# A change to a kernel

A Trainium2 kernel in Tile for eight cores. Each change is traced through the code before it is run; then its result is given, and at the end why.

## The inputs

From the reference program:

~~~python
kernel_name = 'mk_sandwich_d1_jaxref_r8_7c907a'
~~~

The reference program's inputs, by name, type and shape, before any split over the cores:

~~~text
L0_attn_x: bfloat16 [16, 512, 128]
L0_attn_w_qkv: bfloat16 [384, 128]
L0_attn_b_qkv: bfloat16 [384]
L0_attn_w_lepe: bfloat16 [128, 1, 3]
L0_attn_b_lepe: bfloat16 [128]
L0_ffn_gate_w: bfloat16 [8, 128]
L0_ffn_gate_b: bfloat16 [8]
L0_ffn_w1: bfloat16 [8, 256, 128]
L0_ffn_b1: bfloat16 [8, 256]
L0_ffn_w3: bfloat16 [8, 256, 128]
L0_ffn_b3: bfloat16 [8, 256]
L0_ffn_w2: bfloat16 [8, 128, 128]
L0_ffn_b2: bfloat16 [8, 128]
L0_ffn_sw1: bfloat16 [256, 128]
L0_ffn_sb1: bfloat16 [256]
L0_ffn_sw3: bfloat16 [256, 128]
L0_ffn_sb3: bfloat16 [256]
L0_ffn_sw2: bfloat16 [128, 128]
L0_ffn_sb2: bfloat16 [128]
~~~

## The kernel

This version passes the check below. Lines that stand in the diff are not repeated here, as marked.

~~~python
import contextlib
import numpy as np
import ml_dtypes
# ... lines 4 to 12 stand in the diff
    P = 128
    ident = np.eye(P, dtype=np.float32)
    swap = np.zeros((P, P), np.float32)
    for c in range(P):
        swap[c, c ^ 1] = 1.0
    c = np.arange(P)
    m = (c % 8) // 2
    freq = np.exp((2 * m).astype(np.float32) * np.float32(-np.log(10000.0) / 8))
    col = np.arange(512)
    tok = 2 * (col % 256) + col // 256
    ang = tok.astype(np.float32)[None, :] * freq[:, None].astype(np.float32)
    cos = np.cos(ang)
    sin = np.sin(ang) * np.where(c % 2 == 0, -1.0, 1.0)[:, None]
    mask = np.stack([((c % 64) // 8 == i).astype(np.float32) for i in range(8)], 1)
    cws = np.zeros((P, 8, 128), np.float32)
    for e in range(8):
# ... lines 29 to 35 stand in the diff
        o += v.shape[1]
    return np.concatenate(list(parts.values()), 1).astype(ml_dtypes.bfloat16), off
def kernel(tc, ins, outs):
    nc = tc.nc
    V, S, G, T = nc.vector, nc.scalar, nc.gpsimd, nc.tensor
    out = outs[0]
    x = ins["L0_attn_x"]
    cdata, coff = _consts()
    cdram = nc.inline_tensor(cdata, name="kconsts")
    es = contextlib.ExitStack()
    cp = es.enter_context(tc.sbuf_pool(name="cp", bufs=1))
    wp = es.enter_context(tc.sbuf_pool(name="wp", bufs=2))
    pS = es.enter_context(tc.psum_pool(name="pS", bufs=2))
    pU = es.enter_context(tc.psum_pool(name="pU", bufs=1))
    pM = es.enter_context(tc.psum_pool(name="pM", bufs=3))
    def bc(ap, n):
        return ap.unsqueeze(len(ap.shape)).broadcast_to(list(ap.shape) + [n])
    xt = cp.tile([128, 2, 2, 2, 128], BF, name="xt")
    xv = x[:, :, :].rearrange("b (h p t) c -> b h p t c", h=2, t=2)
    K = cp.tile([128, cdata.shape[1]], BF, name="K")
    n1, n2 = coff["cos"][0], coff["cws"][0]
    wq = cp.tile([128, 3, 128], BF, name="wq")
    bq = cp.tile([128, 3], BF, name="bq")
    wl = cp.tile([128, 3], BF, name="wl")
    bl = cp.tile([1, 128], BF, name="bl")
# ... lines 61 to 67 stand in the diff
    nc.sync.dma_start(out=bl[:], in_=ins["L0_attn_b_lepe"][:].rearrange("(o c) -> o c", o=1))
    for h in range(2):
        nc.sync.dma_start(out=xt[:, 1, h], in_=xv[1, h])
    wn = cp.tile([128, 9, 2, 2, 128], BF, name="wn")
    bn = cp.tile([128, 9, 2, 2], BF, name="bn")
    for k, nm in enumerate(("w1", "w3")):
        nc.sync.dma_start(out=wn[:, 0:8, k, :, :],
                          in_=ins["L0_ffn_" + nm][:, :, :].rearrange("e (f s) d -> f e s d", s=2))
        nc.sync.dma_start(out=wn[:, 8, k, :, :],
                          in_=ins["L0_ffn_s" + nm][:, :].rearrange("(f s) d -> f s d", s=2))
    for k, nm in enumerate(("b1", "b3")):
        nc.sync.dma_start(out=bn[:, 0:8, k, :], in_=ins["L0_ffn_" + nm][:, :].rearrange("e (f s) -> f e s", s=2))
        nc.sync.dma_start(out=bn[:, 8, k, :], in_=ins["L0_ffn_s" + nm][:].rearrange("(f s) -> f s", s=2))
    w2n = cp.tile([128, 9, 128], BF, name="w2n")
    nc.sync.dma_start(out=w2n[:, 0:8, :], in_=ins["L0_ffn_w2"][:, :, :].rearrange("e d f -> d e f"))
    nc.sync.dma_start(out=w2n[:, 8, :], in_=ins["L0_ffn_sw2"][:, :])
    nc.sync.dma_start(out=K[:, n2:], in_=cdram[:, n2:])
    gwn = cp.tile([8, 128], BF, name="gwn")
    nc.sync.dma_start(out=gwn[:], in_=ins["L0_ffn_gate_w"][:, :])
    gb = cp.tile([128, 8], BF, name="gb")
    nc.sync.dma_start(out=gb[:], in_=ins["L0_ffn_gate_b"][:].partition_broadcast(128))
    b2a = cp.tile([9, 128], BF, name="b2a")
    nc.sync.dma_start(out=b2a[0:8, :], in_=ins["L0_ffn_b2"][:, :])
    nc.sync.dma_start(out=b2a[8:9, :], in_=ins["L0_ffn_sb2"][:].rearrange("(o f) -> o f", o=1))
    def C(k, lo=0, hi=None):
        o, n = coff[k]
        return K[:, o + lo:o + (n if hi is None else hi)]
    epsc = cp.tile([128, 1], F32, name="epsc")
# ... lines 96 to 101 stand in the diff
    V.memset(xn[:, :, :, :, 127:128], 1.0)
    xnT = cp.tile([128, 2, 2, 258], BF, name="xnT")
    V.memset(xnT[:, :, :, 0:1], 0.0)
    V.memset(xnT[:, :, :, 257:258], 0.0)
    Va = cp.tile([128, 2, 4, 16, 9], BF, name="Va")
    V.memset(Va[:, :, :, :, 8:9], 1.0)
    xTs = [cp.tile([128, 2, 128], BF, name="xTs%d" % i) for i in range(2)]
    for i in range(2):
        V.memset(xTs[i][96:128], 1.0)
    def rstd_pool(st, n):
        r = wp.tile([128, n], F32, name="rp%d" % n)
        G.tensor_scalar(out=r[:], in0=st[:, :, 1], scalar1=1e-5, scalar2=1.0, op0=OP.add, op1=OP.mult)
        G.tensor_tensor(out=r[:], in0=r[:], in1=mh[:, :n], op=OP.pow)
        return r
    def rstd_act(st, n):
        r = wp.tile([128, n], F32, name="ra%d" % n)
        S.activation(r[:], st[:, :, 1], A.Sqrt, bias=epsc[:])
        V.reciprocal(out=r[:], in_=r[:])
        return r
    WQ = cp.tile([128, 6, 128], BF, name="WQ")
    wqp = cp.tile([128, 3, 128], BF, name="wqp")
# ... lines 123 to 128 stand in the diff
        G.tensor_copy(out=wqp[:, 2, 127:128], in_=bq[:, 2:3])
        p = pM.tile([128, 3, 128], BF, name="pmt", tag="pm")
# ... lines 131 to 137 stand in the diff
            G.tensor_scalar(out=dg[:, t, :], in0=C("ident"), scalar1=w3[:, t:t + 1], scalar2=1.0, op0=OP.mult,
                            op1=OP.mult)
        p = pM.tile([128, 3, 128], F32, name="pm", tag="pm")
        for t in range(3):
            T.matmul(p[:, t, :], lhsT=wqp[:, 2, :], rhs=dg[:, t, :], start=True, stop=(t != 1))
            if t == 1:
                T.matmul(p[:, t, :], lhsT=C("e127")[0:1, :], rhs=bl[:], start=False, stop=True)
        V.tensor_copy(out=WQ[:, 3:6, :], in_=p[:])
# ... lines 146 to 159 stand in the diff
        yield
        p = pM.tile([128, 2, 128], BF, name="pmt", tag="pm")
        for t in range(2):
            T.transpose(out=p[:, t, :], in_=xn[:, b, h, t, :], identity=C("ident"))
        V.tensor_copy(out=xnT[:, b, :, 1 + 128 * h:129 + 128 * h], in_=p[:])
        yield
        rhs = xnT[:, b, :, 1 + 128 * h:129 + 128 * h]
        cs, sn = (C(k).rearrange("p (t q) -> p t q", t=2)[:, :, sl] for k in ("cos", "sin"))
        f = {}
        for s in (1, 0):
            p = pM.tile([128, 2, 128], F32, name="pm", tag="pm")
# ... lines 171 to 179 stand in the diff
            f1 = wp.tile([128, 2, 128], BF, name="f1")
# ... lines 181 to 234 stand in the diff
    gT = cp.tile([128, 8], BF, name="gT")
    wnp = cp.tile([128, 9, 4, 128], BF, name="wnp")
    def ffn_weights():
        for e in range(9):
            w = wn[:, e].rearrange("p k s d -> p (k s) d")
            G.tensor_tensor(out=wnp[:, e, :, 0:127], in0=w[:, :, 0:127], in1=bc(w[:, :, 127], 127), op=OP.subtract)
            G.tensor_copy(out=wnp[:, e, :, 127], in_=bn[:, e].rearrange("p k s -> p (k s)"))
            p = pM.tile([128, 4, 128], BF, name="pmt", tag="pm")
            for q in range(4):
                T.transpose(out=p[:, q, :], in_=wnp[:, e, q, :], identity=C("ident"))
            V.tensor_copy(out=WF[:, e], in_=p[:])
            yield
        for lo, hi in ((0, 5), (5, 9)):
            p = pM.tile([128, 5, 128], BF, name="pmt", tag="pm")
            for e in range(lo, hi):
                T.transpose(out=p[:, e - lo, :], in_=w2n[:, e, :], identity=C("ident"))
            V.tensor_copy(out=W2[:, lo:hi, :], in_=p[:, :hi - lo, :])
            yield
        p = pM.tile([128, 8], BF, name="pmt", tag="pm")
        T.transpose(out=p[:], in_=gwn[:], identity=C("ident")[0:8, 0:8])
# ... lines 255 to 406 stand in the diff
            if not da:
                da = next(a, "end") == "end"
# ... lines 409 to 422 stand in the diff
~~~

## The check

Each version is built for the chip and then run in the instruction-level simulator with its race detector on. The run must end, and the outputs must be finite and agree with the reference within bounds. A version can fail by a data race, a semaphore race, a deadlock, NaN or inf, wrong values, a read of memory that it has not written, or a refusal by the build. The simulator fills memory that was never written with NaN and refuses most reads of bytes that still belong to an earlier tile. Tile gives a tile its slot at its first write; tiles of one tag take their slots in the order in which the code first writes them, while other ready work may be reordered; a deadlock over slots is found when the kernel is built.

## Change 1, to the kernel above

~~~diff
--- before.py
+++ after.py
@@ -4,9 +4,12 @@
 from concourse import mybir
 BF = mybir.dt.bfloat16
 F32 = mybir.dt.float32
+I32 = mybir.dt.int32
 A = mybir.ActivationFunctionType
 OP = mybir.AluOpType
 AX = mybir.AxisListType
+SCALE = float(1.0 / np.sqrt(8.0))
+SAFE_BOUND = 64.0 / SCALE
 def input_shard_spec():
     return {"L0_attn_x": (("core_a", "core_b", "hbm"), None, None)}
 def _consts():
@@ -29,7 +32,8 @@
         cws[e, e, :] = 1.0
     e127 = np.zeros((P, 128), np.float32)
     e127[0, 127] = 1.0
-    parts = dict(ident=ident, swap=swap, mask=mask, e127=e127, cos=cos, sin=sin, cws=cws.reshape(P, 1024))
+    hblk = (c[:, None] // 8 == c[None, :] // 8).astype(np.float32)
+    parts = dict(ident=ident, swap=swap, mask=mask, e127=e127, hblk=hblk, cos=cos, sin=sin, cws=cws.reshape(P, 1024))
     off, o = {}, 0
     for k, v in parts.items():
         off[k] = (o, v.shape[1])
@@ -61,7 +65,7 @@
     nc.sync.dma_start(out=xt[:, 0, 0], in_=xv[0, 0])
     nc.scalar.dma_start(out=wq[:], in_=ins["L0_attn_w_qkv"][:, :].rearrange("(s p) c -> p s c", p=128))
     nc.sync.dma_start(out=xt[:, 0, 1], in_=xv[0, 1])
-    nc.gpsimd.dma_start(out=bq[:], in_=ins["L0_attn_b_qkv"][:].rearrange("(s p) -> p s", p=128))
+    nc.scalar.dma_start(out=bq[:], in_=ins["L0_attn_b_qkv"][:].rearrange("(s p) -> p s", p=128))
     nc.sync.dma_start(out=K[:, :n1], in_=cdram[:, :n1])
     nc.sync.dma_start(out=K[:, n1:n2], in_=cdram[:, n1:n2])
     nc.sync.dma_start(out=wl[:], in_=ins["L0_attn_w_lepe"][:, :, :].rearrange("c o k -> c (o k)"))
@@ -96,6 +100,12 @@
     neg1 = cp.tile([128, 1], F32, name="neg1")
     V.memset(epsc[:], 1e-5)
     V.memset(neg1[:], -1.0)
+    ones = cp.tile([128, 256], BF, name="ones")
+    V.memset(ones[:], 1.0)
+    UP, PO = {}, {}
+    chunks = [(0, 0, (0, 1)), (0, 1, (0, 1)), (1, 0, (0, 1)), (1, 1, (0, 1))]
+    NACT = (0, 2, 4, 6, 8)
+    WARM = 20
     mh = cp.tile([128, 8], F32, name="mh")
     V.memset(mh[:], -0.5)
     xn = cp.tile([128, 2, 2, 2, 128], BF, name="xn")
@@ -123,6 +133,9 @@
     msk = cp.tile([128, 8], F32, name="msk")
     w3 = cp.tile([128, 6], F32, name="w3")
     dg = cp.tile([128, 3, 128], BF, name="dg")
+    safe = cp.tile([128, 1], F32, name="safe")
+    unsafe = cp.tile([1, 1], I32, name="unsafe")
+    a1s = cp.tile([128, 4, 2, 128], BF, name="a1s")
     def attn_weights():
         G.tensor_tensor(out=wqp[:, :, 0:127], in0=wq[:, :, 0:127], in1=bc(wq[:, :, 127], 127), op=OP.subtract)
         G.tensor_scalar(out=wqp[:, 0:2, 127], in0=bq[:, 0:2], scalar1=1.0, scalar2=1.0, op0=OP.add, op1=OP.mult)
@@ -131,7 +144,27 @@
         for s in range(3):
             T.transpose(out=p[:, s, :], in_=wqp[:, s, :], identity=C("ident"))
         S.activation(WQ[:, 0:3, :], p[:], A.Copy)
-        G.tensor_copy(out=msk[:], in_=C("mask"))
+    def bound_scores():
+        ssq = cp.tile([128, 2], F32, name="ssq")
+        junk = cp.tile([128, 128], BF, name="junk")
+        for s in range(2):
+            S.activation(junk[:], wq[:, s, :], A.Square, accum_out=ssq[:, s:s + 1])
+        bsq = cp.tile([128, 2], F32, name="bsq")
+        G.tensor_tensor(out=bsq[:], in0=bq[:, 0:2], in1=bq[:, 0:2], op=OP.mult)
+        ssb = cp.tile([128, 2], BF, name="ssb")
+        G.tensor_tensor(out=ssb[:], in0=bsq[:], in1=ssq[:], op=OP.add)
+        p = pM.tile([128, 2], F32, name="pm", tag="pm")
+        T.matmul(p[:], lhsT=C("hblk"), rhs=ssb[:], start=True, stop=True)
+        S.activation(ssq[:], p[:], A.Sqrt, scale=130.5)
+        G.tensor_scalar(out=ssq[:], in0=ssq[:], scalar1=2.85, scalar2=1.0, op0=OP.add, op1=OP.mult)
+        G.tensor_tensor(out=ssq[:, 0:1], in0=ssq[:, 0:1], in1=ssq[:, 1:2], op=OP.mult)
+        bad = cp.tile([128, 1], BF, name="bad")
+        G.tensor_scalar(out=bad[:], in0=ssq[:, 0:1], scalar1=SAFE_BOUND, scalar2=1.0, op0=OP.is_gt, op1=OP.mult)
+        p = pM.tile([128, 1], F32, name="pm", tag="pm")
+        T.matmul(p[:], lhsT=ones[:, 0:128], rhs=bad[:], start=True, stop=True)
+        V.tensor_scalar(out=safe[:], in0=p[:], scalar1=0.5, scalar2=None, op0=OP.is_lt)
+        V.tensor_scalar(out=unsafe[:], in0=p[0:1, :], scalar1=0.5, scalar2=None, op0=OP.is_gt)
+        G.tensor_scalar(out=msk[:], in0=C("mask"), scalar1=safe[:, 0:1], scalar2=1.0, op0=OP.mult, op1=OP.mult)
     def lepe_weights():
         G.tensor_copy(out=w3[:, 0:3], in_=wl[:])
         for t in range(3):
@@ -146,14 +179,14 @@
         yield
     Qr = cp.tile([128, 2, 2, 256], BF, name="Qr")
     Km = cp.tile([128, 2, 8, 2, 256], BF, name="Km")
-    def front(b, h, use_act):
+    def front(b, h, mode, Qd=None, Kd=None, Vd=None):
         sl = slice(128 * h, 128 * h + 128)
         st6 = wp.tile([128, 2, 6], F32, name="st6")
         st = wp.tile([128, 2, 2], F32, name="st")
         for t in range(2):
             V.bn_stats(out=st6[:, t, :], in_=xt[:, b, h, t, :])
             V.bn_aggr(out=st[:, t, :], in_=st6[:, t, :])
-        r = rstd_act(st, 2) if use_act else rstd_pool(st, 2)
+        r = rstd_act(st, 2) if mode == "first" else rstd_pool(st, 2)
         for t in range(2):
             V.tensor_scalar(out=xn[:, b, h, t, 0:127], in0=xt[:, b, h, t, 0:127], scalar1=st[:, t, 0:1],
                             scalar2=r[:, t:t + 1], op0=OP.subtract, op1=OP.mult)
@@ -171,9 +204,9 @@
             T.matmul(p[:], lhsT=WQ[:, s, :], rhs=rhs, start=True, stop=True)
             ex = wp.tile([128, 2, 128], BF, name="ex")
             S.activation(ex[:], p[:], A.Exp, bias=neg1[:])
-            f[s] = wp.tile([128, 2, 128], BF, name="f")
+            f[s] = wp.tile([128, 2, 128], BF, name="f%d" % s)
             V.scalar_tensor_tensor(out=f[s][:], in0=ex[:], scalar=1.0, in1=p[:], op0=OP.min, op1=OP.max)
-        yield
+            yield
         for s in (1, 0):
             p2 = pM.tile([128, 2, 128], F32, name="pm", tag="pm")
             T.matmul(p2[:], lhsT=C("swap"), rhs=f[s][:], start=True, stop=True)
@@ -181,54 +214,106 @@
             V.tensor_tensor(out=f1[:], in0=f[s][:], in1=cs, op=OP.mult)
             f2 = wp.tile([128, 2, 128], BF, name="f2")
             V.tensor_tensor(out=f2[:], in0=p2[:], in1=sn, op=OP.mult)
-            if s == 1:
+            if s == 0:
+                V.tensor_tensor(out=Qr[:, b, :, sl] if Qd is None else Qd[:, b, :, sl], in0=f1[:], in1=f2[:],
+                                op=OP.add)
+            elif Kd is not None:
+                V.tensor_tensor(out=Kd[:, b, :, sl], in0=f1[:], in1=f2[:], op=OP.add)
+            else:
                 kr = wp.tile([128, 2, 128], BF, name="kr")
                 V.tensor_tensor(out=kr[:], in0=f1[:], in1=f2[:], op=OP.add)
                 for i in range(8):
-                    if i < 2:
-                        V.tensor_scalar(out=Km[:, b, i, :, sl], in0=kr[:], scalar1=msk[:, i:i + 1], scalar2=None,
-                                        op0=OP.mult)
+                    o = Km[:, b, i, :, sl]
+                    if i < 4:
+                        V.tensor_scalar(out=o, in0=kr[:], scalar1=msk[:, i:i + 1], scalar2=None, op0=OP.mult)
+                    elif mode == "first" and i >= 6:
+                        S.activation(o, kr[:], A.Copy, scale=msk[:, i:i + 1])
                     else:
-                        G.tensor_scalar(out=Km[:, b, i, :, sl], in0=kr[:], scalar1=msk[:, i:i + 1], scalar2=1.0,
-                                        op0=OP.mult, op1=OP.mult)
-            else:
-                V.tensor_tensor(out=Qr[:, b, :, sl], in0=f1[:], in1=f2[:], op=OP.add)
+                        G.tensor_scalar(out=o, in0=kr[:], scalar1=msk[:, i:i + 1], scalar2=1.0, op0=OP.mult,
+                                        op1=OP.mult)
             yield
         p = pM.tile([128, 2, 128], F32, name="pm", tag="pm")
         for t in range(2):
             T.matmul(p[:, t, :], lhsT=xnT[:, b, t, 1 + 128 * h:129 + 128 * h], rhs=WQ[:, 2, :], start=True, stop=True)
-        V.tensor_copy(out=Va[:, b, 2 * h:2 * h + 2, :, 0:8], in_=p[:].rearrange("p t (n d) -> p t n d", d=8))
-        yield
-    UP = {}
-    def attention(b, h):
+        pv = p[:].rearrange("p t (n d) -> p t n d", d=8)
+        if Vd is None:
+            V.tensor_scalar(out=Va[:, b, 2 * h:2 * h + 2, :, 0:8], in0=pv, scalar1=safe[:, 0:1], scalar2=None,
+                            op0=OP.mult)
+        else:
+            V.tensor_copy(out=Vd[:, b, 2 * h:2 * h + 2, :, :], in_=pv)
+        yield
+    def guarded_attention():
+        Q2 = cp.tile([128, 2, 2, 256], BF, name="Q2")
+        K2 = cp.tile([128, 2, 2, 256], BF, name="K2")
+        V2 = cp.tile([128, 2, 4, 16, 8], BF, name="V2")
+        for b in range(2):
+            for h in range(2):
+                drain(front(b, h, "slow", Q2, K2, V2))
+        mk = wp.tile([128, 8], F32, name="mk", bufs=1)
+        V.tensor_copy(out=mk[:], in_=C("mask"))
+        for b in range(2):
+            for i in range(8):
+                km = wp.tile([128, 2, 256], BF, name="km")
+                V.tensor_scalar(out=km[:], in0=K2[:, b], scalar1=mk[:, i:i + 1], scalar2=None, op0=OP.mult)
+                for tt in range(2):
+                    rows = slice(64 * tt, 64 * tt + 64)
+                    hd = 8 * tt + i
+                    for ch in range(4):
+                        h, t = ch // 2, ch % 2
+                        s = pM.tile([128, 512], F32, name="pm", tag="pm")
+                        T.matmul(s[:], lhsT=Q2[rows, b, t, 128 * h:128 * h + 128],
+                                 rhs=km[rows].rearrange("p t q -> p (t q)"), start=True, stop=True,
+                                 tile_position=(64 * tt, 0))
+                        nm = wp.tile([128, 2], F32, name="nm")
+                        V.tensor_reduce(out=nm[:, 0:1], in_=s[:], axis=AX.X, op=OP.max)
+                        V.tensor_scalar(out=nm[:, 0:1], in0=nm[:, 0:1], scalar1=-SCALE, scalar2=None, op0=OP.mult)
+                        e = wp.tile([128, 512], BF, name="es")
+                        S.activation(e[:], s[:], A.Exp, scale=SCALE, bias=nm[:, 0:1], accum_out=nm[:, 1:2])
+                        V.reciprocal(out=nm[:, 1:2], in_=nm[:, 1:2])
+                        pt = pM.tile([128, 4, 128], BF, name="pmt", tag="pm")
+                        for j in range(4):
+                            T.transpose(out=pt[:, j, :], in_=e[:, 128 * j:128 * j + 128], identity=C("ident"))
+                        eT = wp.tile([128, 4, 128], BF, name="eT")
+                        V.tensor_copy(out=eT[:], in_=pt[:])
+                        u = pM.tile([128, 8], F32, name="pm", tag="pm")
+                        for j in range(4):
+                            T.matmul(u[:], lhsT=eT[:, j, :], rhs=V2[:, b, 2 * (j % 2) + j // 2, hd, :],
+                                     start=(j == 0), stop=(j == 3))
+                        V.tensor_scalar(out=a1s[:, 2 * b + h, t, 8 * hd:8 * hd + 8], in0=u[:], scalar1=nm[:, 1:2],
+                                        scalar2=None, op0=OP.mult)
+    def attention(cid):
+        b, h, ts = chunks[cid]
+        nt = len(ts)
+        gn = 4 // nt
         sl = slice(128 * h, 128 * h + 128)
         U = pU.tile([128, 2, 16, 9], F32, name="U")
-        for ii in range(4):
+        n, total = 0, 16 * nt * 4
+        for ii in range(8 // gn):
             for kt in range(4):
                 kh, ktt = kt // 2, kt % 2
-                s = pS.tile([128, 2, 2, 2, 128], F32, name="s")
-                for gp in range(2):
+                s = pS.tile([128, 2, gn, nt, 128], F32, name="s")
+                for g in range(gn):
                     for tt in range(2):
                         rows = slice(64 * tt, 64 * tt + 64)
-                        T.matmul(s[:, tt, gp], lhsT=Km[rows, b, 2 * ii + gp, ktt, 128 * kh:128 * kh + 128],
-                                 rhs=Qr[rows, b, :, sl], start=True, stop=True, tile_position=(64 * tt, 0))
-                e = wp.tile([128, 2, 2, 2, 128], BF, name="e", bufs=3)
-                S.activation(e[:], s[:], A.Exp, scale=float(1.0 / np.sqrt(8.0)))
+                        T.matmul(s[:, tt, g], lhsT=Km[rows, b, gn * ii + g, ktt, 128 * kh:128 * kh + 128],
+                                 rhs=Qr[rows, b, ts[0]:ts[0] + nt, sl], start=True, stop=True,
+                                 tile_position=(64 * tt, 0))
+                e = wp.tile([128, 2, gn, nt, 128], BF, name="e", bufs=4)
+                S.activation(e[:], s[:], A.Exp, scale=SCALE)
                 for tt in range(2):
-                    for gp in range(2):
-                        hd = 8 * tt + 2 * ii + gp
-                        for t in range(2):
-                            first = (ii, kt, tt, gp, t) == (0, 0, 0, 0, 0)
-                            last = (ii, kt, tt, gp, t) == (3, 3, 1, 1, 1)
-                            T.matmul(U[:, t, hd, :], lhsT=e[:, tt, gp, t, :], rhs=Va[:, b, kt, hd, :],
-                                     start=first, stop=last)
+                    for g in range(gn):
+                        hd = 8 * tt + gn * ii + g
+                        for t in range(nt):
+                            T.matmul(U[:, t, hd, :], lhsT=e[:, tt, g, t, :], rhs=Va[:, b, kt, hd, :],
+                                     start=(n == 0), stop=(n == total - 1))
+                            n += 1
                 yield
-        rd = wp.tile([128, 2, 16], F32, name="rd")
-        V.reciprocal(out=rd[:], in_=U[:, :, :, 8])
-        a1 = wp.tile([128, 2, 128], F32, name="a1")
-        V.tensor_tensor(out=a1[:].rearrange("p t (n d) -> p t n d", d=8), in0=U[:, :, :, 0:8], in1=bc(rd[:], 8),
+        rd = wp.tile([128, nt, 16], F32, name="rd")
+        V.reciprocal(out=rd[:], in_=U[:, 0:nt, :, 8])
+        a1 = wp.tile([128, nt, 128], F32, name="a1")
+        V.tensor_tensor(out=a1[:].rearrange("p t (n d) -> p t n d", d=8), in0=U[:, 0:nt, :, 0:8], in1=bc(rd[:], 8),
                         op=OP.mult)
-        UP[b, h] = a1
+        UP[cid] = a1
         yield
     WF = cp.tile([128, 9, 4, 128], BF, name="WF")
     W2 = cp.tile([128, 9, 128], BF, name="W2")
@@ -255,152 +340,184 @@
         V.tensor_copy(out=gT[:], in_=p[:])
         yield
     mine = cp.tile([128, 4, 2, 128], BF, name="mine")
-    def post(b, h, tail):
-        ci = 2 * b + h
-        a1 = UP[b, h]
-        p = pM.tile([128, 2, 128], F32, name="pm", tag="pm")
-        for t in range(2):
+    def post(cid):
+        b, h, ts = chunks[cid]
+        nt = len(ts)
+        a1 = UP[cid]
+        p = pM.tile([128, nt, 128], F32, name="pm", tag="pm")
+        for j, t in enumerate(ts):
             o = 1 + 128 * h
             prv = xnT[:, b, 1, o - 1:o + 127] if t == 0 else xnT[:, b, 0, o:o + 128]
             nxt = xnT[:, b, 1, o:o + 128] if t == 0 else xnT[:, b, 0, o + 1:o + 129]
             for tap, l in enumerate((prv, xnT[:, b, t, o:o + 128], nxt)):
-                T.matmul(p[:, t, :], lhsT=l, rhs=WQ[:, 3 + tap, :], start=(tap == 0), stop=(tap == 2))
+                T.matmul(p[:, j, :], lhsT=l, rhs=WQ[:, 3 + tap, :], start=(tap == 0), stop=False)
+            T.matmul(p[:, j, :], lhsT=C("ident"), rhs=a1s[:, 2 * b + h, t, :], start=False, stop=True)
         V.tensor_tensor(out=a1[:], in0=a1[:], in1=p[:], op=OP.add)
-        st6 = wp.tile([128, 2, 6], F32, name="st6b")
-        st = wp.tile([128, 2, 2], F32, name="stb")
-        for t in range(2):
+        yield
+        st6 = wp.tile([128, nt, 6], F32, name="st6b")
+        st = wp.tile([128, nt, 2], F32, name="stb")
+        for t in range(nt):
             V.bn_stats(out=st6[:, t, :], in_=a1[:, t, :])
             V.bn_aggr(out=st[:, t, :], in_=st6[:, t, :])
-        r = rstd_pool(st, 2)
-        yield
-        x2 = wp.tile([128, 2, 128], F32, name="x2")
-        for t in range(2):
+        r = rstd_pool(st, nt)
+        yield
+        x2 = wp.tile([128, nt, 128], F32, name="x2")
+        for t in range(nt):
             V.tensor_scalar(out=a1[:, t, :], in0=a1[:, t, :], scalar1=st[:, t, 0:1], scalar2=r[:, t:t + 1],
                             op0=OP.subtract, op1=OP.mult)
-        V.tensor_tensor(out=x2[:], in0=a1[:], in1=xt[:, b, h], op=OP.add)
-        st6 = wp.tile([128, 2, 6], F32, name="st6b")
-        st = wp.tile([128, 2, 2], F32, name="stb")
-        for t in range(2):
+        V.tensor_tensor(out=x2[:], in0=a1[:], in1=xt[:, b, h, ts[0]:ts[0] + nt], op=OP.add)
+        yield
+        st6 = wp.tile([128, nt, 6], F32, name="st6b")
+        st = wp.tile([128, nt, 2], F32, name="stb")
+        for t in range(nt):
             V.bn_stats(out=st6[:, t, :], in_=x2[:, t, :])
             V.bn_aggr(out=st[:, t, :], in_=st6[:, t, :])
-        r = rstd_pool(st, 2)
-        yield
-        x2n = wp.tile([128, 2, 128], BF, name="x2n")
-        for t in range(2):
+        r = rstd_pool(st, nt)
+        yield
+        x2n = wp.tile([128, nt, 128], BF, name="x2n")
+        for t in range(nt):
             V.tensor_scalar(out=x2n[:, t, :], in0=x2[:, t, :], scalar1=st[:, t, 0:1], scalar2=r[:, t:t + 1],
                             op0=OP.subtract, op1=OP.mult)
-        p = pM.tile([128, 2, 128], BF, name="pmt", tag="pm")
-        for t in range(2):
+        p = pM.tile([128, nt, 128], BF, name="pmt", tag="pm")
+        for t in range(nt):
             T.transpose(out=p[:, t, :], in_=x2n[:, t, :], identity=C("ident"))
-        xB = xTs[ci % 2]
-        V.tensor_copy(out=xB[0:127], in_=p[0:127])
-        xT = wp.tile([128, 2, 128], BF, name="xT")
+        xB = xTs[cid % 2]
+        V.tensor_copy(out=xB[0:127, 0:nt], in_=p[0:127])
+        xT = wp.tile([128, nt, 128], BF, name="xT")
         V.tensor_copy(out=xT[:], in_=p[:])
         yield
-        p = pM.tile([128, 2, 8], F32, name="pm", tag="pm")
-        for t in range(2):
+        p = pM.tile([128, nt, 8], F32, name="pm", tag="pm")
+        for t in range(nt):
             T.matmul(p[:, t, :], lhsT=xT[:, t, :], rhs=gT[:], start=True, stop=True)
-        mx = wp.tile([128, 2], F32, name="mx")
+        mx = wp.tile([128, nt], F32, name="mx")
         V.tensor_reduce(out=mx[:], in_=p[:], axis=AX.X, op=OP.max)
-        lg = wp.tile([128, 2, 8], F32, name="lg")
+        lg = wp.tile([128, nt, 8], F32, name="lg")
         V.tensor_tensor(out=lg[:], in0=p[:], in1=bc(mx[:], 8), op=OP.subtract)
         S.activation(lg[:], lg[:], A.Exp)
-        sm = wp.tile([128, 2], F32, name="sm")
+        yield
+        sm = wp.tile([128, nt], F32, name="sm")
         V.tensor_reduce(out=sm[:], in_=lg[:], axis=AX.X, op=OP.add)
         V.reciprocal(out=sm[:], in_=sm[:])
         V.tensor_tensor(out=lg[:], in0=lg[:], in1=bc(sm[:], 8), op=OP.mult)
-        bi = wp.tile([128, 2, 8], F32, name="bi")
-        V.tensor_tensor(out=bi[:], in0=lg[:], in1=gb[:].unsqueeze(1).broadcast_to([128, 2, 8]), op=OP.add)
-        tp = wp.tile([128, 2, 8], F32, name="tp")
-        for t in range(2):
+        bi = wp.tile([128, nt, 8], F32, name="bi")
+        V.tensor_tensor(out=bi[:], in0=lg[:], in1=gb[:].unsqueeze(1).broadcast_to([128, nt, 8]), op=OP.add)
+        tp = wp.tile([128, nt, 8], F32, name="tp")
+        for t in range(nt):
             V.max(out=tp[:, t, :], in_=bi[:, t, :])
         V.tensor_tensor(out=bi[:], in0=bi[:], in1=bc(tp[:, :, 1], 8), op=OP.is_ge)
-        cw = wp.tile([128, 2, 9], BF, name="cw")
+        cw = wp.tile([128, nt, 9], BF, name="cw")
         V.memset(cw[:, :, 8:9], 1.0)
         V.tensor_tensor(out=cw[:, :, 0:8], in0=lg[:], in1=bi[:], op=OP.mult)
-        p = pM.tile([9, 2, 128], BF, name="pmt", tag="pm")
-        for t in range(2):
+        yield
+        p = pM.tile([9, nt, 128], BF, name="pmt", tag="pm")
+        for t in range(nt):
             T.transpose(out=p[:, t, :], in_=cw[:, t, :], identity=C("ident"))
-        cwT = wp.tile([9, 256], BF, name="cwT")
+        cwT = wp.tile([9, nt * 128], BF, name="cwT")
         V.tensor_copy(out=cwT[:], in_=p[:].rearrange("p a b -> p (a b)"))
-        yield
-        act = wp.tile([128, 9, 256], BF, name="act")
-        for pr in (4, 0, 1, 2, 3):
-            es_ = (2 * pr, 2 * pr + 1) if pr < 4 else (8,)
-            n = len(es_)
-            hp = wp.tile([128, 2, 2, 256], BF, name="hp")
-            for k, e in enumerate(es_):
-                h1 = pM.tile([128, 2, 256], F32, name="pm", tag="pm")
-                for s in range(2):
-                    T.matmul(h1[:, s, :], lhsT=WF[:, e, s, :], rhs=xB[:], start=True, stop=True)
-                h3 = pM.tile([128, 2, 256], F32, name="pm", tag="pm")
-                for s in range(2):
-                    T.matmul(h3[:, s, :], lhsT=WF[:, e, 2 + s, :], rhs=xB[:], start=True, stop=True)
-                h1c = wp.tile([128, 2, 256], BF, name="h1c")
-                if tail or e % 2 == 0:
+        PO[cid] = (x2, xB, cwT)
+        yield
+    def ffn(cid, nact):
+        b, h, ts = chunks[cid]
+        nt = len(ts)
+        x2, xB, cwT = PO[cid]
+        n = 128 * nt
+        un = 2 // nt
+        act = wp.tile([128, 9, n], BF, name="act")
+        units = [(8,)] + [tuple(range(un * u, un * u + un)) for u in range(8 // un)]
+        groups = [units[0:1]] + [units[1 + 2 * g:3 + 2 * g] for g in range(len(units) // 2)]
+        un_i = 0
+        for gi, grp in enumerate(groups):
+            el = [e for u in grp for e in u]
+            ne = len(el)
+            hp = wp.tile([128, 2, 4 // nt, n], BF, name="hp")
+            k = 0
+            for u in grp:
+                m = len(u)
+                h1 = pM.tile([128, 2, m, n], F32, name="pm", tag="pm")
+                for j, e in enumerate(u):
+                    for s in range(2):
+                        T.matmul(h1[:, s, j, :], lhsT=WF[:, e, s, :], rhs=xB[:, 0:nt], start=True, stop=True)
+                h3 = pM.tile([128, 2, m, n], F32, name="pm", tag="pm")
+                for j, e in enumerate(u):
+                    for s in range(2):
+                        T.matmul(h3[:, s, j, :], lhsT=WF[:, e, 2 + s, :], rhs=xB[:, 0:nt], start=True, stop=True)
+                h1c = wp.tile([128, 2, m, n], BF, name="h1c")
+                if un_i % 9 in nact:
                     S.activation(h1c[:], h1[:], A.Copy)
                 else:
                     V.tensor_copy(out=h1c[:], in_=h1[:])
-                V.tensor_tensor(out=hp[:, :, k, :], in0=h3[:], in1=h1c[:], op=OP.mult)
-                if k + 1 < n:
-                    yield
-            gl = wp.tile([128, 2, 256], BF, name="gl")
-            V.tensor_scalar(out=gl[:, :n], in0=hp[:, 0, :n], scalar1=7.0, scalar2=None, op0=OP.min)
-            th = wp.tile([128, 2, 256], BF, name="th")
-            S.activation(th[:, :n], gl[:, :n], A.Tanh, scale=0.851)
-            ll = wp.tile([128, 2, 256], BF, name="ll")
-            V.tensor_scalar(out=ll[:, :n], in0=hp[:, 1, :n], scalar1=-7.0, scalar2=7.0, op0=OP.max, op1=OP.min)
-            if pr < 4:
-                cwp = pM.tile([128, 2, 256], F32, name="pm", tag="pm")
-                for k, e in enumerate(es_):
+                un_i += 1
+                V.tensor_tensor(out=hp[:, :, k:k + m, :], in0=h3[:], in1=h1c[:], op=OP.mult)
+                k += m
+                yield
+            gl = wp.tile([128, 4 // nt, n], BF, name="gl")
+            V.tensor_scalar(out=gl[:, :ne], in0=hp[:, 0, :ne], scalar1=7.0, scalar2=None, op0=OP.min)
+            th = wp.tile([128, 4 // nt, n], BF, name="th")
+            S.activation(th[:, :ne], gl[:, :ne], A.Tanh, scale=0.851)
+            ll = wp.tile([128, 4 // nt, n], BF, name="ll")
+            V.tensor_scalar(out=ll[:, :ne], in0=hp[:, 1, :ne], scalar1=-7.0, scalar2=7.0, op0=OP.max, op1=OP.min)
+            if gi:
+                cwp = pM.tile([128, 4 // nt, n], F32, name="pm", tag="pm")
+                for k, e in enumerate(el):
                     T.matmul(cwp[:, k, :], lhsT=C("cws")[0:9, 128 * e:128 * e + 128], rhs=cwT[:], start=True, stop=True)
                 V.scalar_tensor_tensor(out=ll[:], in0=ll[:], scalar=1.0, in1=cwp[:], op0=OP.add, op1=OP.mult)
             else:
-                V.tensor_scalar(out=ll[:, :n], in0=ll[:, :n], scalar1=1.0, scalar2=None, op0=OP.add)
-            G.tensor_scalar(out=th[:, :n], in0=th[:, :n], scalar1=0.5, scalar2=0.5, op0=OP.mult, op1=OP.add)
-            G.tensor_tensor(out=th[:, :n], in0=th[:, :n], in1=gl[:, :n], op=OP.mult)
-            V.tensor_tensor(out=act[:, 2 * pr:2 * pr + n, :], in0=ll[:, :n], in1=th[:, :n], op=OP.mult)
+                V.tensor_scalar(out=ll[:, :ne], in0=ll[:, :ne], scalar1=1.0, scalar2=None, op0=OP.add)
+            G.tensor_scalar(out=th[:, :ne], in0=th[:, :ne], scalar1=0.5, scalar2=0.5, op0=OP.mult, op1=OP.add)
+            G.tensor_tensor(out=th[:, :ne], in0=th[:, :ne], in1=gl[:, :ne], op=OP.mult)
+            e0 = el[0]
+            V.tensor_tensor(out=act[:, e0:e0 + ne, :], in0=ll[:, :ne], in1=th[:, :ne], op=OP.mult)
             yield
-        p = pM.tile([128, 2, 128], F32, name="pm", tag="pm")
-        for t in range(2):
+        p = pM.tile([128, nt, 128], F32, name="pm", tag="pm")
+        for t in range(nt):
             T.matmul(p[:, t, :], lhsT=cwT[:, 128 * t:128 * t + 128], rhs=b2a[:], start=True, stop=False)
             for e in (8, 0, 1, 2, 3, 4, 5, 6, 7):
                 T.matmul(p[:, t, :], lhsT=act[:, e, 128 * t:128 * t + 128], rhs=W2[:, e, :], start=False, stop=(e == 7))
-        st6 = wp.tile([128, 2, 6], F32, name="st6b")
-        st = wp.tile([128, 2, 2], F32, name="stb")
-        for t in range(2):
+        st6 = wp.tile([128, nt, 6], F32, name="st6b")
+        st = wp.tile([128, nt, 2], F32, name="stb")
+        for t in range(nt):
             V.bn_stats(out=st6[:, t, :], in_=p[:, t, :])
             V.bn_aggr(out=st[:, t, :], in_=st6[:, t, :])
-        r = rstd_pool(st, 2)
-        y = wp.tile([128, 2, 128], F32, name="y")
-        for t in range(2):
+        r = rstd_pool(st, nt)
+        y = wp.tile([128, nt, 128], F32, name="y")
+        for t in range(nt):
             V.tensor_scalar(out=y[:, t, :], in0=p[:, t, :], scalar1=st[:, t, 0:1], scalar2=r[:, t:t + 1],
                             op0=OP.subtract, op1=OP.mult)
-        V.tensor_tensor(out=mine[:, ci], in0=x2[:], in1=y[:], op=OP.add)
-        send(ci)
+        V.tensor_tensor(out=mine[:, 2 * b + h, ts[0]:ts[0] + nt], in0=x2[:], in1=y[:], op=OP.add)
+        send(cid)
         yield
     every = cp.tile([128, 4, 8, 256], BF, name="every")
-    def send(ci):
-        cc.remote_dma_broadcast_einops(every[:, ci], mine[:, ci].rearrange("p t c -> p (t c)"),
-                                       remote_sem=cc.sems[ci], repeat="R p f -> S p R f")
-    def store(ci):
-        b, h = ci // 2, ci % 2
-        cc.wait_inc(cc.sems[ci], 16, acquire=[every[:, ci]])
-        nc.sync.dma_start(out=out[:, :, :].rearrange("(r b) (h p t) c -> b h p r (t c)", b=2, h=2, t=2)[b, h],
-                          in_=every[:, ci])
+    def send(cid):
+        b, h, ts = chunks[cid]
+        lo, hi = 128 * ts[0], 128 * (ts[-1] + 1)
+        ci = 2 * b + h
+        cc.remote_dma_broadcast_einops(every[:, ci, :, lo:hi], mine[:, ci, ts[0]:ts[-1] + 1].rearrange("p t c -> p (t c)"),
+                                       remote_sem=cc.sems[cid], repeat="R p f -> S p R f")
+    def store(cid):
+        b, h, ts = chunks[cid]
+        ci = 2 * b + h
+        cc.wait_inc(cc.sems[cid], 16, acquire=[every[:, ci]])
+        ov = out[:, :, :].rearrange("(r b) (h p t) c -> b h p r t c", b=2, h=2, t=2)[b, h]
+        ev = every[:, ci].rearrange("p r (t c) -> p r t c", t=2)
+        if len(ts) == 2:
+            nc.sync.dma_start(out=ov.rearrange("p r t c -> p r (t c)"), in_=every[:, ci])
+        else:
+            nc.sync.dma_start(out=ov[:, :, ts[0]], in_=ev[:, :, ts[0]])
     def drain(g):
         for _ in g:
             pass
-    def weave(main, side, every=1):
-        done = False
-        for n, _ in enumerate(main):
-            if not done and n % every == 0:
+    def weave(main, side, ratio):
+        done, acc = False, 0.0
+        for _ in main:
+            acc += ratio
+            while acc >= 1.0 and not done:
+                acc -= 1.0
                 done = next(side, "end") == "end"
         if not done:
             drain(side)
     def chain(*gs):
         for g in gs:
-            yield from g
+            yield from (g() if callable(g) else g)
     def par(a, b):
         da = db = False
         while not (da and db):
@@ -409,14 +526,24 @@
             if not db:
                 db = next(b, "end") == "end"
             yield
-    with tc.collective(replica_groups=[list(range(8))], shared_outs=[every[:]], sems=4) as cc:
+    with tc.collective(replica_groups=[list(range(8))], shared_outs=[every[:]], sems=len(chunks)) as cc:
+        G.memset(a1s[:], 0.0)
+        pw = pU.tile([128, 2, 16, 9], F32, name="U")
+        for _ in range(WARM):
+            T.matmul(pw[:].rearrange("p t n d -> p (t n d)")[:, 0:256], lhsT=ones[:, 0:128], rhs=ones[:, 0:256],
+                     start=True, stop=True)
         attn_weights()
-        drain(par(front(0, 0, True), front(0, 1, True)))
-        weave(attention(0, 0), chain(lepe_weights(), front(1, 0, False), front(1, 1, False), ffn_weights()))
-        weave(attention(0, 1), post(0, 0, False))
-        weave(attention(1, 0), post(0, 1, False))
-        weave(attention(1, 1), post(1, 0, False))
-        drain(post(1, 1, True))
-        for ci in range(4):
-            store(ci)
+        bound_scores()
+        drain(par(front(0, 0, "first"), front(0, 1, "first")))
+        bad = nc.values_load(unsafe[0:1, 0:1], min_val=0, max_val=1, skip_runtime_bounds_check_because="0 or 1")
+        with tc.If(bad == 1, preferred_fallthrough_block=False):
+            guarded_attention()
+        weave(attention(0), chain(lepe_weights(), front(1, 0, ""), front(1, 1, ""), ffn_weights()), 2.0)
+        full = lambda c: chain(post(c), lambda: ffn(c, NACT))
+        weave(attention(1), full(0), 1.6)
+        weave(attention(2), full(1), 1.6)
+        weave(attention(3), full(2), 1.6)
+        drain(chain(post(3), lambda: ffn(3, range(9))))
+        for c in range(len(chunks)):
+            store(c)
     es.close()
~~~

### Trace

1. Hunks in order.
 - Header: `I32`, `SCALE`, `SAFE_BOUND = 64.0 / SCALE`.
 - `_consts`: a 128-column `hblk` goes in before `cos`.
 - DMA: `bq` moves from the gpsimd queue to the scalar queue.
 - Setup: `ones`, `chunks` (four, each with both t), `NACT`, `WARM`.
 - Weights: `safe`, `unsafe`, `a1s`; new `bound_scores`, with two `pm` tiles; `msk` is now written there.
 - `front`: a `mode`; `f[s]` is renamed from "f" to "f%d" % s; the yield moves into that loop; Km is split over V, S and G; `Va` is scaled by `safe`.
 - New `guarded_attention`, with tags `mk`, `km`, `nm`, `es`, `eT`.
 - `attention`: takes chunk, `gn`, `nt`; tag `e` gets bufs=4.
 - `post` and `ffn` are split, handing over through `PO`; an identity matmul adds `a1s`.
 - `send`/`store` go by `cid`; `weave` takes a ratio; `chain` takes callables.
 - Driver: warm-up matmuls into tag U, `tc.If`, new order.

2. Constants. `n1 = coff["cos"][0]`, and `hblk` stands before `cos` in `parts`, so `K[:, :n1]` loads it together with ident, swap, mask and e127. `C("hblk")` is 128 columns wide and takes its offset from `coff`. Its bytes are loaded before use; closed by that DMA.

3. `bound_scores` operands. `S.activation(junk[:], wq[:, s, :], A.Square, accum_out=ssq[:, s:s + 1])` writes fp32 columns 0 and 1. G reads only SBUF tiles (`bsq`, `ssq`, `safe`, K); the two PSUM reads are by S (`A.Sqrt`) and V (`safe`, `unsafe`). The Trainium skill's PSUM page bars GpSimd from PSUM, and no G line here has a PSUM operand. `msk` is written by the last line of `bound_scores`, called before `front`, which is its first reader. Legal as printed.

4. PSUM space. With nt=2 and gn=2 the `s` tile is 2·2·2·128·4 = 4096 B, two banks; pS with bufs=2 takes 4. pU takes 1, pM takes 3. That makes 8 of 8. The warm-up tile is `pw = pU.tile([128, 2, 16, 9], F32, name="U")` beside attention's `U = pU.tile(..., name="U")`. With no `tag=` on either, the pool's one slot serves both only if the name is what groups them; a separate group would need a ninth bank. Likewise `rstd_pool` and `rstd_act` both assign to a variable `r` under different names, and `f[s] = ...` has no plain variable. So a tile without `tag=` is grouped under its `name`; that reading is used below.

5. The rename in `front`. Can the new names meet an existing one? For s = 1, `f[s] = wp.tile([128, 2, 128], BF, name="f%d" % s)` gives the name "f1". The next loop has `f1 = wp.tile([128, 2, 128], BF, name="f1")`, likewise from `wp`, likewise without a tag. Both belong to group "f1", which has wp's bufs=2: two slots. The name "f0" has no other user.

6. One front alone, by hand. First loop, s=1: tile a = f[1] takes slot 0. s=0: f[0] goes to group "f0". Second loop, s=1: the product tile b takes slot 1; it is written by `V.tensor_tensor(out=f1[:], in0=f[s][:], in1=cs, op=OP.mult)`, which reads a. s=0: product tile c needs a slot. Tile a's readers are the swap matmul and b's write, neither of which needs c, so slot 0 comes free and c takes it. A single front gets through, so sharing the name is not by itself fatal.

7. Two fronts together: `drain(par(front(0, 0, "first"), front(0, 1, "first")))`. `par` steps a once and b once each round. Both fronts have the same number of yields, and each first-loop trip now ends in a `yield`. Call the fronts A and B. The rounds from the first loop on are:
 - round s=1: A writes A.f[1], then B writes B.f[1];
 - round s=0: A.f[0], then B.f[0], group "f0", two slots, both fit;
 - next round, second loop s=1: A's product tile A.f1, then B's product tile B.f1.
 In group "f1" the order of first writes is A.f[1], B.f[1], A.f1, B.f1, and then the s=0 products.

8. Slots: A.f[1] takes slot 0 and B.f[1] slot 1. A.f1's first write needs a third slot, so one of the two must be released first. A.f[1] is released after its last reader; its readers are `T.matmul(p2[:], lhsT=C("swap"), rhs=f[s][:], ...)` and the `tensor_tensor` that writes A.f1. That write waits for a release which itself waits for that write. Can B's slot free it instead? B.f[1]'s readers include the write of B.f1, which comes after A.f1 in the group's order and needs a slot as well. Neither slot can come free.

9. Can reordering of ready work dissolve it? Tiles of one tag are first written in code order, so A.f1 cannot be taken before B.f[1], nor B.f1 before A.f1. In the passing code the name "f" differed from "f1": the four f tiles shared two slots, but A's readers of `f` wrote a different group, so they could run and release. That escape is gone. The cycle does not depend on timing; it is found when the schedule is built.

10. Remaining places. The accumulation in U issues 4·4·2·2·2 = 128 matmuls, which equals `total = 16 * nt * 4` = 128, so start comes at n=0 and stop at 127. The zero region of the one start is U's bank, as the Trainium skill's PSUM page has it, and the later columns overwrite first. In `post` each j group runs whole (three taps, then ident) before the next j's start, so no open sum is cleared. In the safe case `a1s` is zero by `G.memset(a1s[:], 0.0)` and adds nothing; in the unsafe case `msk` and `Va` are zeroed by `safe`, leaving `a1s` as the result.

11. `ffn`: nt=2 gives un=1, units (8),(0)…(7), groups of one and then pairs; `hp` is 2·2·256, matching k up to 2. `h1` is 2·1·256 fp32 = 2048 B, one bank. `sems=len(chunks)` is 4, and `cc.sems[cid]` is used once per chunk by send and wait. `PO` is filled by `post` before the lambda runs `ffn`. No second fault appears in these.

12. Weighing. The self-wait in group "f1" under `par` is certain on every schedule and is met during the build, before any data is computed. The one premise is that an untagged tile's group is its `name`, which the shared "U" supports. The forecast is a deadlock over slots at the first write of front (0,0)'s `f1` product tile.

Verdict before the run: it deadlocks (chance of passing: 4 in 100).

### Result

The version deadlocked.

~~~text
concourse.bass_interp.DeadlockException: Deadlock detected!
Tile cw_4833 (needed by I-4834, InstMemset from kernel.py::409) is waiting for a slot of tag 'cw' (without tag= or offset=, a tile's tag is its name) of pool 'wp' (bufs=2); all of that tag's slots are held by cw_3841, cw_4337.
Tile f1_290 (needed by I-291, InstTensorTensor from kernel.py::214) is waiting for a slot of tag 'f1' (without tag= or offset=, a tile's tag is its name) of pool 'wp' (bufs=2); all of that tag's slots are held by f1_268, f1_274.
Tile f2_324 (needed by I-325, InstTensorTensor from kernel.py::216) is waiting for a slot of tag 'f2' (without tag= or offset=, a tile's tag is its name) of pool 'wp' (bufs=2); all of that tag's slots are held by f2_292, f2_308.
If the tiles on a line above must be live at the same time, raise bufs= for their tag or give some of them another tag.
Core 0, ins I-295, InstTensorTensor from kernel.py::224 deadlocked waiting for instruction I-291, InstTensorTensor from kernel.py::214 to complete in instruction I-295
Core 0, ins I-296, InstTensorScalarPtr from kernel.py::228 deadlocked waiting for instruction I-295, InstTensorTensor from kernel.py::224 to complete in instruction I-296
Core 0, ins I-297, InstTensorScalarPtr from kernel.py::228 deadlocked waiting for instruction I-295, InstTensorTensor from kernel.py::224 to complete in instruction I-297
Core 0, ins I-300, InstTensorScalarPtr from kernel.py::232 deadlocked waiting for instruction I-295, InstTensorTensor from kernel.py::224 to complete in instruction I-300
Core 0, ins I-301, InstTensorScalarPtr from kernel.py::232 deadlocked waiting for instruction I-295, InstTensorTensor from kernel.py::224 to complete in instruction I-301
Core 0, ins I-302, InstActivation from kernel.py::230 deadlocked waiting for instruction I-295, InstTensorTensor from kernel.py::224 to complete in instruction I-302
[cut]
~~~

## Trying a fix

Steps 5 to 9 hold: `f1_290`, a product tile needed by I-291, waits in tag 'f1' of `wp` (bufs=2) while `f1_268` and `f1_274`, the two fronts' `f[1]`, hold both slots. The repair needs a name for `f[s]` that no other tile has.

~~~diff
--- before.py
+++ after.py
@@ -205,5 +205,5 @@
             ex = wp.tile([128, 2, 128], BF, name="ex")
             S.activation(ex[:], p[:], A.Exp, bias=neg1[:])
-            f[s] = wp.tile([128, 2, 128], BF, name="f%d" % s)
+            f[s] = wp.tile([128, 2, 128], BF, name="fexp%d" % s)
             V.scalar_tensor_tensor(out=f[s][:], in0=ex[:], scalar=1.0, in1=p[:], op0=OP.min, op1=OP.max)
             yield
~~~

The two fronts' elu tiles now fill "fexp1" and "fexp0", two slots each, and the products alone rotate through "f1", whose readers need no later slot of that tag. The `cw` and `f2` waits look like consequences of the stopped vector work. The patch adds one wp tag of 2 x 512 bytes per partition, which is small. The remaining risk is a hidden fault in the `tc.If` arm or the guard's bound, neither of which has run yet. Chance of passing: 87 in 100.

The patched version passed the check.

The run confirms the rename: the build now ends and the check passes, with the `cw` and `f2` waits gone though their lines were left alone. It does not show which side of `tc.If(bad == 1, ...)` ran, and the patched version was not run on a chip. The patch cures the fault, adds no order, gives up no part of the change and costs one more tag in `wp`. Renaming the product tile instead would break the same sharing.

## Why change 1 failed

The rule is the message's own: "without tag= or offset=, a tile's tag is its name". A formatted name such as "f%d" % s can therefore join an existing tag. Before the change the `f[s]` tiles were named "f", so the writes of the products, which read them, took slots of another tag and could go ahead while both slots of "f" were held.

On a chip. The build stops while the instructions are being ordered, so no program exists and nothing reaches a chip.

The trace in hindsight. Steps 7 and 8 decided it, and the pass with only the name changed bears them out.

Step 3 is false in "the two PSUM reads": `bound_scores` has three, `A.Sqrt`, `safe` and `unsafe`, from two PSUM tiles. Its list of the tiles that G reads also leaves out `bq`, which is in SBUF too, so its end holds.

Step 10 is too wide in "`msk` and `Va` are zeroed by `safe`": only `Va[..., 0:8]` is scaled, and column 8 keeps its `V.memset(..., 1.0)`. The U sum still gives 0 over a nonzero divisor, so its end holds.

The message settles the premise of step 4, that an untagged tile's tag is its name. The passes of steps 10 and 11 concern lines that the patched version keeps.

To carry over. When a tile is renamed, expand any formatted name and compare it with every other name or tag that serves as a tag in the same pool. Where two generators are interleaved, list the first writes of the shared tag in order against its bufs, and see whether a use of a held tile must wait, directly or through other work, for the first write of a tile that waits for that tag.
